# Splitting the load of the first tiles' gather indices so that the opening gathers can start sooner

A Trainium2 kernel in raw Bass, reviewed for correctness before it was run.

## The reference

~~~python
import numpy as np
import jax
import jax.numpy as jnp
def _softmax(x, axis=-1):
    return jax.nn.softmax(x, axis=axis)
def _gelu(x):
    return jax.nn.gelu(x, approximate=True)
def _silu(x):
    return jax.nn.silu(x)
def _sigmoid(x):
    return jax.nn.sigmoid(x)
def _layernorm(x, axis=-1, eps=1e-05):
    m = jnp.mean(x, axis=axis, keepdims=True)
    v = jnp.var(x, axis=axis, keepdims=True)
    return (x - m) / jnp.sqrt(v + eps)
def _scatter_add(tgt, idx, src, axis=0):
    return tgt.at[idx].add(src)
def _segment_sum(src, seg, n):
    return jax.ops.segment_sum(src, seg, n)
kernel_name = 'mk_gnn_preln_d1_gnn_r32_5e6e5a'
def setup_inputs(seed: int=0):
    np.random.seed(seed)
    _w = jnp.asarray
    def _rec_inputs():
        import jax
        import jax.numpy as jnp
        _gk = jax.random.key(seed)
        x = -0.0003713 + 1 * jax.random.normal(jax.random.fold_in(_gk, 1), (50000, 256), jnp.float32)
        src = jax.random.randint(jax.random.fold_in(_gk, 2), (25000,), 0, 50000, jnp.int32)
        dst = jnp.minimum((50000 * jax.random.uniform(jax.random.fold_in(_gk, 3), (25000,)) ** 2.0).astype(jnp.int32), 49999)
        _o = jnp.argsort(dst, stable=True)
        src = src[_o]
        dst = dst[_o]
        edge_attr_256 = -6.47781e-05 + 0.999943 * jax.random.normal(jax.random.fold_in(_gk, 12), (25000, 256), jnp.float32)
        return (x, src, dst, edge_attr_256)
    x, src, dst, edge_attr_256 = _rec_inputs()
    def _L0_gnn_setup():
        import jax, jax.numpy as jnp
        import numpy as np
        N_NODES = 50000
        N_EDGES = 25000
        DIM2 = 256
        N_TYPES = 256
        N_HEADS = 4
        TEMP = 1.0
        key = jax.random.key(seed)
        ks = jax.random.split(key, 8)
        src_embedding = jax.random.normal(ks[0], (N_NODES, DIM2), jnp.float32)
        edge_embedding = jax.random.normal(ks[1], (N_EDGES, DIM2), jnp.float32)
        src_idx = jax.random.randint(ks[2], (N_EDGES,), 0, N_NODES)
        dst_idx = jax.random.randint(ks[3], (N_EDGES,), 0, N_NODES)
        W_fc = jax.random.normal(ks[4], (N_TYPES, DIM2), jnp.float32) / np.sqrt(DIM2)
        b_fc = jnp.zeros((N_TYPES,), jnp.float32)
        Q = jax.random.normal(ks[5], (N_HEADS, N_TYPES), jnp.float32) / np.sqrt(N_TYPES)
        Wg = jax.random.normal(ks[6], (N_HEADS, N_TYPES), jnp.float32) / np.sqrt(N_TYPES)
        bg = jnp.zeros((N_HEADS,), jnp.float32)
        return {'src_embedding': src_embedding, 'edge_embedding': edge_embedding, 'W_fc': W_fc, 'b_fc': b_fc, 'Q': Q, 'Wg': Wg, 'bg': bg, 'src_idx': src_idx, 'dst_idx': dst_idx}
    _L0_gnn_all = _L0_gnn_setup()
    _L0_gnn_in = {k: v for k, v in _L0_gnn_all.items() if k in ('W_fc', 'b_fc', 'Q', 'Wg', 'bg')}
    del _L0_gnn_all
    return {'x': x, 'src': src, 'dst': dst, 'edge_attr_256': edge_attr_256, 'L0_gnn_W_fc': _L0_gnn_in['W_fc'], 'L0_gnn_b_fc': _L0_gnn_in['b_fc'], 'L0_gnn_Q': _L0_gnn_in['Q'], 'L0_gnn_Wg': _L0_gnn_in['Wg'], 'L0_gnn_bg': _L0_gnn_in['bg']}
def reference(x, src, dst, edge_attr_256, L0_gnn_W_fc, L0_gnn_b_fc, L0_gnn_Q, L0_gnn_Wg, L0_gnn_bg):
    import jax
    import jax.numpy as jnp
    def _L0_gnn_ref(src_embedding, edge_embedding, W_fc, b_fc, Q, Wg, bg, src_idx, dst_idx):
        import jax, jax.numpy as jnp
        import numpy as np
        N_NODES = 50000
        N_EDGES = 25000
        DIM2 = 256
        N_TYPES = 256
        N_HEADS = 4
        TEMP = 1.0
        msg = jax.nn.relu(src_embedding[src_idx] + edge_embedding)
        p = msg @ W_fc.T + b_fc
        scores = p @ Q.T / TEMP
        smax = jax.ops.segment_max(scores, dst_idx, num_segments=N_NODES)
        smax = jnp.where(jnp.isfinite(smax), smax, 0.0)
        w = jnp.exp(scores - smax[dst_idx])
        denom = jax.ops.segment_sum(w, dst_idx, num_segments=N_NODES)
        alpha = w / jnp.maximum(denom[dst_idx], 1e-09)
        pooled = jnp.stack([jax.ops.segment_sum(alpha[:, h:h + 1] * p, dst_idx, num_segments=N_NODES) for h in range(N_HEADS)], axis=1)
        deg = jax.ops.segment_sum(jnp.ones((p.shape[0],), p.dtype), dst_idx, num_segments=N_NODES)
        mean_p = jax.ops.segment_sum(p, dst_idx, num_segments=N_NODES) / jnp.maximum(deg, 1.0)[:, None]
        gate = jax.nn.softmax(mean_p @ Wg.T + bg, axis=-1)
        predict = jax.nn.sigmoid(jnp.einsum('nh,nht->nt', gate, pooled))
        return predict
    h = jnp.maximum(_layernorm(x, axis=-1), 0.0)
    x = x + _L0_gnn_ref(h, edge_attr_256, L0_gnn_W_fc, L0_gnn_b_fc, L0_gnn_Q, L0_gnn_Wg, L0_gnn_bg, src, dst)
    return x
_drawn_inputs = setup_inputs
def setup_inputs(seed=0):
    import zlib
    import numpy as np
    out = dict(_drawn_inputs(seed))
    spreads = {'L0_gnn_b_fc': (0.0, 0.737), 'L0_gnn_bg': (0.0, 0.8)}
    factors = {'L0_gnn_Q': 6.237, 'L0_gnn_Wg': 8.0}
    for name, (base, spread) in spreads.items():
        noise = np.random.default_rng([zlib.crc32(name.encode()), seed]).standard_normal(out[name].shape)
        drawn = base * np.exp(spread * noise) if base else spread * noise
        out[name] = jnp.asarray(drawn.astype(out[name].dtype))
    for name, factor in factors.items():
        out[name] = (out[name] * factor).astype(out[name].dtype)
    return out
~~~

## The kernel before

This version passed the check below.

Parts that the change does not touch are left out, as marked.

~~~python
from contextlib import ExitStack
import concourse.bass as bass
from concourse import mybir
F32 = mybir.dt.float32
I32 = mybir.dt.int32
ALU = mybir.AluOpType
ACT = mybir.ActivationFunctionType
AX = mybir.AxisListType
P = 128
BIG = 1.0e30
LN_EPS = 1e-5
BODY = 16
ADD_LAG, TURN_LAG, RELU_LAG, MUL_LAG, OUT_LAG = 1, 2, 3, 4, 6
def gnn_layer(nc, x, src, dst, edge_attr, w_fc, b_fc, q_w, g_w, b_g, out):
    N, D = x.shape
    E = src.shape[0]
    T = w_fc.shape[0]
    H = q_w.shape[0]
    K = 2 * H
    C = 2 * H + 1
    KD, KT = D // P, T // P
    TILES = -(-E // P)
    LAST = E - (TILES - 1) * P
    BLK = -(-TILES // P)
    TP = BLK * P
    NODES = -(-N // P)
    NP1 = NODES + 1
    PAD = 1 << 16
    SHIFT = P.bit_length() - 1
    NT = T + K
    RING = 124
    QUADS = -(-TILES // 4)
    STAGE = 8
    SPILL = TILES - RING - STAGE
    BEHIND = 12
    AHEAD_OF_PE = 36
    FIRST = 8
    TAIL = 16
    PARTS, PART = 4, 147
    COLS = PARTS * PART
    COUNT_ROW = 96
    TURNS_IN = (0, 1, 6)
    assert RING % 4 == 0 and SPILL % STAGE == 0 and SPILL <= RING and TILES % 4 == 0
    LN_GROUPS = ([(t, 1) for t in (0, 1)] + [(t, 2) for t in (2, 4, 6)] + [(t, 4) for t in range(8, TILES - 8, 4)]
                 + [(t, 2) for t in range(TILES - 8, TILES - 2, 2)] + [(t, 1) for t in (TILES - 2, TILES - 1)])
    LN_GROUP_OF = [g for g, (t0, n) in enumerate(LN_GROUPS) for _ in range(n)]
    MEASURED_IN = ([-3, -2, -1, -1, 0, 1, 2, 3, 4, 4, 5, 5] + [t - 6 for t in range(12, TILES - 8)]
                   + [TILES - 12, TILES - 11] + [t - 4 for t in range(TILES - 6, TILES - 2)]
                   + [t - 3 for t in (TILES - 2, TILES - 1)])
    COLLECTED_IN = [MEASURED_IN[t0 + n - 1] for t0, n in LN_GROUPS]
    assert len(LN_GROUP_OF) == len(MEASURED_IN) == TILES and MEASURED_IN == sorted(MEASURED_IN)
    assert all(c + 2 < t0 + 1 for c, (t0, n) in zip(COLLECTED_IN, LN_GROUPS))
    GROUP = 4
    GROUPS = -(-NODES // GROUP)
    STEPS = TILES + NODES - 1
    AHEAD = 12
    HALF = AHEAD // 2
    TURNS = STEPS // AHEAD
    NEEDS = STEPS // HALF
    WORDS = 2 * HALF
    HALVES = -(-STEPS // HALF)
    THREES = -(-(N // (GROUP * P)) // 3)
    POS = 12
    SLOTS = POS // 4
# ... lines 65 to 67 left out
    FULL = N // (GROUP * P)
    assert GROUPS == FULL + 1 and FULL % 2 == 1
    LAST_WHOLE = (N - FULL * GROUP * P) // P
    XS, YS = 4, 4
    PERIOD = 12
    ROUNDS = FULL // PERIOD
    BY_POOL = (0,)
    assert PERIOD % SLOTS == 0 and PERIOD % XS == 0 and LAST_WHOLE == 2 and N % P and FULL % PERIOD == 1
    scratch = nc.dram_tensor("p_spill", [SPILL // 4 * P, 4 * T], F32).ap()
    words_out = nc.dram_tensor("words", [P, 16], I32).ap()
    with ExitStack() as ctx:
        def sb(name, shape, dt=F32):
            return ctx.enter_context(nc.sbuf_tensor(name, shape, dt))
        def sem(name):
            return ctx.enter_context(nc.semaphore(name))
        bank = ctx.enter_context(nc.psum_tensor("bank", [P, 8, 512], F32))
        p_keep = sb("p_keep", [P, RING + STAGE, T])
        arena = sb("arena", [P, 10240])
        logits = sb("logits", [P, TP, K])
        w_all = sb("w_all", [P, KD, NT])
        bias = sb("bias", [P, NT])
        ident = sb("ident", [P, P])
        ones = sb("ones", [P, P])
        step_tile = sb("step_tile", [P, STEPS])
        rel = sb("rel", [P, STEPS])
        wgt = sb("wgt", [P, STEPS])
        dst_f = sb("dst_f", [P, BLK, P])
        idx = sb("idx", [P, TP], I32)
        spread = sb("spread", [P, AHEAD, P])
        zero = sb("zero", [P, 1])
        stats = sb("stats", [P, BODY, 6])
        mv = sb("mv", [P, BODY, 2])
        rstd = sb("rstd", [P, BODY])
        negmr = sb("negmr", [P, BODY])
        eps = sb("eps", [P, 1])
        bg_b = sb("bg_b", [P, H])
        column = sb("column", [P, P], I32)
        tab = sb("tab", [P, 48])
        tab_i = sb("tab_i", [P, 48], I32)
        next_i = sb("next_i", [P, BLK, 2], I32)
        next_f = sb("next_f", [P, BLK, 2])
        tile_f = sb("tile_f", [P, BLK])
        tile_i = sb("tile_i", [P, BLK], I32)
        node_of = sb("node_of", [P, BLK])
        node_i = sb("node_i", [P, BLK], I32)
        path = sb("path", [P, HALVES, WORDS], I32)
        path_of = path[0:1, :, :].rearrange("p t w -> p (t w)")
        few = sb("few", [P, 2 * P], I32)
        needs_of, done_of, free_of = few[0:1, :], few[32:33, :], few[64:65, :]
        o = 0
        xg = arena[:, o:o + BODY * D].rearrange("p (t d) -> p t d", d=D); o += BODY * D
        ea = arena[:, o:o + BODY * D].rearrange("p (t d) -> p t d", d=D); o += BODY * D
        u = arena[:, o:o + 4 * D].rearrange("p (t d) -> p t d", d=D); o += 4 * D
        msg_t = arena[:, o:o + 4 * D].rearrange("p (t c e) -> p t c e", c=KD, e=P); o += 4 * D
        assert o <= 10240
        RW = BLK * P
        o = XS * GROUP * D
        run = arena[:, o:o + C * RW].rearrange("p (k e) -> p k e", k=C); o += C * RW
        tot = arena[:, o:o + C * RW].rearrange("p (k e) -> p k e", k=C); o += C * RW
        joins = arena[:, o:o + RW + 1]; o += RW + 1
        neg = arena[:, o:o + RW + 1]; o += RW + 1
        in_first = arena[:, o:o + RW]; o += RW
        in_last = arena[:, o:o + RW]; o += RW
        end = arena[:, o:o + RW]; o += RW
        def small(base, o, *dims):
            n = 1
            for d in dims:
                n *= d
            flat_ = base[:, o:o + n]
            names = "abcd"[:len(dims)]
            if len(dims) > 1:
                flat_ = flat_.rearrange("p (" + " ".join(names) + ") -> p " + " ".join(names),
                                        **{k: d for k, d in zip(names[1:], dims[1:])})
            return flat_, o + n
        cm, o = small(arena, o, BLK, 2)
        one_node, o = small(arena, o, BLK)
        wc, o = small(arena, o, BLK, 2)
        cneg, o = small(arena, o, BLK, 2)
        wneg, o = small(arena, o, BLK)
        keep_cols, o = small(arena, o, BLK, 2, C)
        far_m, o = small(arena, o, BLK, 2, H)
        m_all, o = small(arena, o, BLK, 2, H)
        ex, o = small(arena, o, BLK, 2, H)
        dg, o = small(arena, o, BLK, 2)
        mn, o = small(arena, o, BLK, 2, H)
        mx, o = small(arena, o, BLK, 2)
        assert o <= 10240, o
        after_rows = logits[:, :, :].rearrange("p t k -> p (t k)")
        top = after_rows[:, 0:H * RW].rearrange("p (k e) -> p k e", k=H)
        o = H * RW
        chain = after_rows[0:C, o:o + 2 * (TP + 1)].rearrange("p (s t) -> p s t", s=2)
        chain_pads = after_rows[0:C, o:o + 2 * (TP + 1):2 * (TP + 1) - 1]; o += 2 * (TP + 1)
        own, o = small(after_rows, o, BLK, 2, C)
        far, o = small(after_rows, o, BLK, 2, C)
        far_w, o = small(after_rows, o, BLK, 2, C)
        se, o = small(after_rows, o, BLK, 2)
        gain, o = small(after_rows, o, BLK, 2, H)
        assert o <= TP * K, o
        sel_1 = after_rows[:, 0:BLK * STEPS].rearrange("p (b s) -> p b s", b=BLK)
        assert BLK * STEPS <= H * RW + 2 * (TP + 1)
        spare = spread[:, :, :].rearrange("p k n -> p (k n)")
        w_run = spare[:, 0:H * RW].rearrange("p (k e) -> p k e", k=H)
        keep_neg = spare[0:C, H * RW:H * RW + 2 * TP].rearrange("p (s t) -> p s t", s=2)
        keep_row = wgt[0:C, 0:2 * TP].rearrange("p (s t) -> p s t", s=2)
        xin = arena[:, 0:XS * GROUP * D].rearrange("p (s q d) -> p s q d", s=XS, q=GROUP)
        yout = arena[:, XS * GROUP * D:(XS + YS) * GROUP * D].rearrange("p (s q d) -> p s q d", s=YS, q=GROUP)
        tail = p_keep[:, RING - TAIL:RING, :].rearrange("p t d -> p (t d)")
        o = 0
        w_nat = tail[:, o:o + KT * D].rearrange("p (c d) -> p c d", c=KT); o += KT * D
        q_t = tail[:, o:o + KT * K].rearrange("p (c k) -> p c k", c=KT); o += KT * K
        qg = tail[0:K, o:o + T]; o += T
        b_col = tail[:, o:o + KT]; o += KT
        after = tail[:, o:o + BLK * COLS].rearrange("p (b s) -> p b s", b=BLK); o += BLK * COLS
        ended = tail[:, o:o + BLK * P].rearrange("p (b g) -> p b g", b=BLK); o += BLK * P
        change = tail[:, o:o + BLK * P].rearrange("p (b e) -> p b e", b=BLK); o += BLK * P
        count_i = tail[:, o:o + COLS].bitcast(I32); o += COLS
        src_f = tail[:, o:o + TP].rearrange("p (b e) -> p b e", b=BLK); o += TP
        src_i = tail[:, o:o + TP].rearrange("p (b e) -> p b e", b=BLK).bitcast(I32); o += TP
        dst_i = tail[:, o:o + TP].rearrange("p (b e) -> p b e", b=BLK).bitcast(I32); o += TP
        later_i = tail[:, o:o + TP].rearrange("p (b e) -> p b e", b=BLK).bitcast(I32); o += TP
        assert o <= TAIL * T, o
        o = 0
        tile_nj = tab[0:HALVES, o:o + HALF]; o += HALF
        over_k = tab[0:THREES, o:o + 3]; o += 3
        dst_0 = tab[:, o:o + 1]; o += 1
        node_nj = tab[0:HALVES, o:o + HALF]; o += HALF
        place_nj = tab[0:HALVES, o:o + HALF]; o += HALF
        slot_nj = tab[0:HALVES, o:o + HALF]; o += HALF
        kept_nj = tab[0:HALVES, o:o + HALF]; o += HALF
        need_n = tab[0:HALVES, o:o + 1]; o += 1
        done_k = tab[0:THREES, o:o + 3]; o += 3
        low_k, high_k = tab[0:THREES, o:o + 1], tab[0:THREES, o + 1:o + 2]; o += 2
        step_of = tab[:, o:o + BLK]; o += BLK
        assert o <= 48
        o = 16
        words = tab_i[:, 0:16]
        step_nj = tab_i[0:HALVES, o:o + HALF]; o += HALF
        floor_nj = tab_i[0:HALVES, o:o + HALF]; o += HALF
        end_k = tab_i[0:THREES, o:o + 3]; o += 3
        need_i = tab_i[0:HALVES, o:o + 1]; o += 1
        low_i, high_i = tab_i[0:THREES, o:o + 1], tab_i[0:THREES, o + 1:o + 2]; o += 2
        assert o <= 48
        pads_set = sem("pads_set")
        first_in, src_in, dst_in, later_in = sem("first_in"), sem("src_in"), sem("dst_in"), sem("later_in")
        w_in, b_in = sem("w_in"), sem("b_in")
        const_set = sem("const_set")
        src_f32, src_turned, idx_ready = sem("src_f32"), sem("src_turned"), sem("idx_ready")
        w_turned, qg_turned, q_t_ready = sem("w_turned"), sem("qg_turned"), sem("q_t_ready")
        wq_done, w_ready = sem("wq_done"), sem("w_ready")
        table_step, table_summed, rows_copied = sem("table_step"), sem("table_summed"), sem("rows_copied")
        words_stored, words_in = sem("words_stored"), sem("words_in")
        dve_step, pool_step = sem("dve_step"), sem("pool_step")
        gathered = [sem(f"gathered{k}") for k in range(BODY)]
        ea_in = [sem(f"ea_in{k}") for k in range(4)]
        stats_done, mv_done = sem("stats_done"), sem("mv_done")
        std_done, rstd_done, norm_ready = sem("std_done"), sem("rstd_done"), sem("norm_ready")
        ln_done, added, turned, relu_done = sem("ln_done"), sem("added"), sem("turned"), sem("relu_done")
        multiplied, p_out, padded = sem("multiplied"), sem("p_out"), sem("padded")
        spilled = [sem("spilled0"), sem("spilled1")]
        next_in = sem("next_in")
        rows_turned, rows_read = sem("rows_turned"), sem("rows_read")
        keep_ready, keep_turned, keep_set = sem("keep_ready"), sem("keep_turned"), sem("keep_set")
        ends_ready, ends_turned = sem("ends_ready"), sem("ends_turned")
        chain_ready, chain_turned = sem("chain_ready"), sem("chain_turned")
        diff_ready, exp_done = sem("diff_ready"), sem("exp_done")
        c_ready, wgt_summed, wgt_ready = sem("c_ready"), sem("wgt_summed"), sem("wgt_ready")
        spread_ready, stepped = sem("spread_ready"), sem("stepped")
        p_ready, zeroed = sem("p_ready"), sem("zeroed")
        reloaded = [sem("reloaded0"), sem("reloaded1")]
        sig_done, summed = sem("sig_done"), sem("summed")
        x_in = [sem(f"x_in{k}") for k in range(XS)]
        x_pool = [sem(f"x_pool{k}") for k in range(XS)]
        stored = [sem(f"stored{k}") for k in range(YS)]
        def rows_of(t):
            return LAST if t == TILES - 1 else P
        def x_row(t):
            return p_keep[0:rows_of(t), t, :] if t < RING else xg[0:rows_of(t), t % BODY, :]
        bound_by_shape = "the slot is below RING + STAGE and the place below POS by how the table is made"
        block = ctx.enter_context(nc.Block())
        @block.sync
        def _(sp):
            for half in range(2):
                sp.sem_inc(spilled[half], 16)
            ea_rows = edge_attr[0:(TILES - 1) * P, :].rearrange("(t p) d -> p t d", p=P)
            def load_ea(quad):
                if quad >= 4:
                    sp.wait_ge(added, 4 * quad - BODY + 4)
                to = ea[:, 4 * (quad % 4):4 * (quad % 4) + 4, :]
                if quad < QUADS - 1:
                    sp.dma_start(to, ea_rows[:, 4 * quad:4 * quad + 4, :]).then_inc(ea_in[quad % 4], 16)
                else:
                    sp.dma_start(to[:, 0:3, :], ea_rows[:, 4 * quad:4 * quad + 3, :]).then_inc(ea_in[quad % 4], 16)
                    sp.dma_start(to[0:LAST, 3, :], edge_attr[(TILES - 1) * P:E, :]).then_inc(ea_in[quad % 4], 16)
            def spill(n4):
                half = (n4 // 4) % 2
                sp.wait_ge(p_out, (RING + n4 + 4) // 2)
                sp.dma_start(scratch[n4 // 4 * P:(n4 // 4 + 1) * P, :],
                             p_keep[:, RING + 4 * half:RING + 4 * half + 4, :].rearrange("p t d -> p (t d)")
                             ).then_inc(spilled[half], 16)
            whole = (TILES - 1) * P
            def load_tiles(tile, dram, e0, done_):
                n = (whole - e0) // P - P
                sp.dma_start(tile[:, 0, :], dram[e0:e0 + P * P].rearrange("(t e) -> t e", e=P)).then_inc(done_, 16)
                sp.dma_start(tile[0:n, 1, :], dram[e0 + P * P:whole].rearrange("(t e) -> t e", e=P)).then_inc(done_, 16)
                sp.dma_start(tile[n:n + 1, 1, 0:LAST], dram[whole:E].rearrange("(t e) -> t e", t=1)).then_inc(done_, 16)
            with nc.allow_non_contiguous_dma(reason="the indices of the first tiles, turned, once"):
                sp.dma_start(idx[:, 0:FIRST], src[0:FIRST * P].rearrange("(t e) -> e t", e=P)).then_inc(first_in, 16)
            sp.wait_ge(pads_set, 1)
            load_tiles(src_i, src, 0, src_in)
            load_ea(0)
            load_ea(1)
            sp.wait_ge(pads_set, 2)
            load_tiles(dst_i, dst, 0, dst_in)
            load_ea(2)
            sp.wait_ge(pads_set, 3)
            load_tiles(later_i, dst, P, later_in)
            load_ea(3)
            sp.wait_ge(pads_set, 4)
            with nc.allow_non_contiguous_dma(reason="one node for each tile, twice, once"):
                ends_of = dst[0:whole].rearrange("(t e) -> t e", e=P)
                sp.dma_start(next_i[1:P, 0, 0:1], ends_of[0:P - 1, P - 1:P]).then_inc(next_in, 16)
                sp.dma_start(next_i[0:TILES - P, 1, 0:1], ends_of[P - 1:TILES - 1, P - 1:P]).then_inc(next_in, 16)
                sp.dma_start(next_i[0:P, 0, 1:2], ends_of[1:P + 1, 0:1]).then_inc(next_in, 16)
                sp.dma_start(next_i[0:TILES - 2 - P, 1, 1:2], ends_of[P + 1:TILES - 1, 0:1]).then_inc(next_in, 16)
                sp.dma_start(next_i[TILES - 2 - P:TILES - 1 - P, 1, 1:2],
                             dst[whole:whole + 1].rearrange("(t e) -> t e", e=1)).then_inc(next_in, 16)
            for quad in range(4, QUADS):
                if quad == 18:
                    sp.wait_ge(table_step, 40)
                    sp.dma_start(words_out, words).then_inc(words_stored, 16)
                if quad == 21:
                    sp.wait_ge(words_stored, 16)
                    with nc.allow_non_contiguous_dma(reason="words of a table, once"):
                        sp.dma_start(path[0:1, :, :], words_out[0:HALVES, 0:WORDS].rearrange("(o t) w -> o t w", o=1)
                                     ).then_inc(words_in, 16)
                        sp.dma_start(needs_of[:, 0:NEEDS], words_out[0:NEEDS, 12:13].rearrange("t o -> o t")
                                     ).then_inc(words_in, 16)
                        sp.dma_start(done_of[:, 0:THREES], words_out[0:THREES, 13:14].rearrange("t o -> o t")
                                     ).then_inc(words_in, 16)
                        sp.dma_start(free_of[:, 0:SPILL], words_out[0:SPILL, 14:15].rearrange("t o -> o t")
                                     ).then_inc(words_in, 16)
                load_ea(quad)
                n4 = 4 * quad - RING - BEHIND
                if 0 <= n4 < SPILL:
                    spill(n4)
            for n4 in range(4 * QUADS - RING - BEHIND, SPILL, 4):
                spill(n4)
            for half in range(2):
                sp.wait_ge(spilled[half], 16 + 16 * len(range(half, SPILL // 4, 2)))
            sp.wait_ge(words_in, 64)
            sp.wait_ge(c_ready, 1)
            sp.sem_inc(p_ready, RING)
            def reload(quad, half):
                steps = sp.value_load(free_of[:, bass.ds(4 * quad + 3, 1)], min_val=AHEAD + 1, max_val=STEPS + AHEAD)
                sp.wait_ge(stepped, steps)
                sp.dma_start(p_keep[:, bass.ds(4 * quad, 4), :].rearrange("p t d -> p (t d)"),
                             scratch[bass.ds(quad * P, P), :]).then_inc(reloaded[half], 16)
            reload(0, 0)
            reload(1, 1)
            sp.wait_ge(reloaded[0], 16)
            sp.sem_inc(p_ready, 4)
            with sp.Fori(1, SPILL // 8) as pair:
                reload(2 * pair, 0)
                sp.wait_ge(reloaded[1], 16 * pair)
                sp.sem_inc(p_ready, 4)
                reload(2 * pair + 1, 1)
                sp.wait_ge(reloaded[0], 16 * pair + 16)
                sp.sem_inc(p_ready, 4)
            sp.wait_ge(reloaded[1], 16 * (SPILL // 8))
            sp.sem_inc(p_ready, 4 + STAGE)
        @block.gpsimd
        def _(pool):
            pool.memset(ident[:, :], 0.0).then_inc(pool_step, 1)
            pool.wait_ge(pool_step, 1)
            pool.affine_select(out=ident[:, :], in_=ident[:, :], compare_op=ALU.not_equal, fill=1.0, base=0,
                               pattern=[[-1, P]], channel_multiplier=1).then_inc(const_set, 1)
            pool.memset(ones[:, :], 1.0).then_inc(const_set, 1)
            pool.iota(tile_i[:, :], pattern=[[P, BLK]], base=0, channel_multiplier=1).then_inc(const_set, 1)
            pool.memset(eps[:, :], LN_EPS).then_inc(const_set, 1)
            pool.memset(zero[:, :], 0.0).then_inc(const_set, 1)
            pool.iota(step_nj, pattern=[[1, HALF]], base=0, channel_multiplier=HALF).then_inc(const_set, 1)
            pool.iota(end_k, pattern=[[GROUP, 3]], base=GROUP + AHEAD, channel_multiplier=3 * GROUP).then_inc(const_set, 1)
            pool.iota(column[:, :], pattern=[[1, P]], base=0, channel_multiplier=0).then_inc(const_set, 1)
            pool.iota(count_i, pattern=[[1, COLS]], base=0, channel_multiplier=0).then_inc(const_set, 1)
            pool.memset(logits[:, TILES - 1:TP, :], 0.0).then_inc(const_set, 1)
            pool.wait_ge(first_in, 16)
            for t in range(TILES):
                k = t % BODY
                if t == FIRST:
                    pool.wait_ge(idx_ready, 1)
                if t == RING - TAIL:
                    pool.wait_ge(table_summed, PARTS + 3)
                if t >= BODY:
                    pool.wait_ge(gathered[k], 16 * (t // BODY))
                if t >= AHEAD_OF_PE:
                    pool.wait_ge(multiplied, t - AHEAD_OF_PE + 1)
                if t >= RING + BODY:
                    pool.wait_ge(ln_done, t - BODY + 1)
                pool.indirect_dma_start(out=x_row(t), out_offset=None, in_=x,
                                        in_offset=bass.IndirectOffsetOnAxis(ap=idx[0:rows_of(t), t:t + 1], axis=0),
                                        ).then_inc(gathered[k], 16)
            x_later = x[0:FULL * GROUP * P, :].rearrange("(t p) d -> p t d", p=P)
            def add_four(g0, first, more):
                for slot in range(4):
                    pool.wait_ge(sig_done, g0 + slot + 1)
                    if first or slot not in BY_POOL:
                        pool.wait_ge(x_in[slot], g0 * 4 + 16)
                    else:
                        pool.wait_ge(x_pool[slot], g0 * 4)
                    pool.tensor_tensor(yout[:, slot, :, :], yout[:, slot, :, :], xin[:, slot, :, :],
                                       ALU.add).then_inc(summed, 1)
                    if slot in more:
                        pool.wait_ge(summed, g0 + slot + 1)
                        pool.dma_start(xin[:, slot, :, :], x_later[:, bass.ds((g0 + slot + XS) * GROUP, GROUP), :]
                                       ).then_inc(x_pool[slot], 16)
            add_four(0, True, BY_POOL)
            with pool.Fori(1, FULL // 4 - 1) as four:
                add_four(four * 4, False, BY_POOL)
            add_four(FULL - FULL % 4 - 4, False, [k for k in BY_POOL if FULL - FULL % 4 + k < FULL])
            for g in range(FULL - FULL % 4, GROUPS):
                slot = g % 4
                pool.wait_ge(sig_done, g + (2 if g == FULL else 1))
                if g < FULL and slot in BY_POOL:
                    pool.wait_ge(x_pool[slot], 16 * (g // 4))
                elif g == FULL and slot in BY_POOL:
                    pool.wait_ge(x_in[slot], 48)
                else:
                    pool.wait_ge(x_in[slot], 16 * (g // 4) + 16 + (16 if g == FULL else 0))
                whole = GROUP if g < FULL else (N - g * GROUP * P) // P
                ins = pool.tensor_tensor(yout[:, slot, 0:whole, :], yout[:, slot, 0:whole, :],
                                         xin[:, slot, 0:whole, :], ALU.add)
                if g == FULL:
                    left = N % P
                    ins.then_inc(pool_step, 1)
                    pool.wait_ge(pool_step, 2)
                    ins = pool.tensor_tensor(yout[0:left, slot, whole, :], yout[0:left, slot, whole, :],
                                             xin[0:left, slot, whole, :], ALU.add)
                ins.then_inc(summed, 1)
        @block.scalar
        def _(act):
            def normalize(t):
                m, n = t % BODY, rows_of(t)
                act.wait_ge(norm_ready, LN_GROUP_OF[t] + 1)
                if t >= 4:
                    act.wait_ge(turned, t - 4 + 1)
                nc.scalar.activation(u[0:n, t % 4, :], x_row(t), ACT.Relu, bias=negmr[0:n, m:m + 1],
                                     scale=rstd[0:n, m:m + 1]).then_inc(ln_done, 1)
            def relu(t):
                n = rows_of(t)
                act.wait_ge(turned, t + 1)
                if t >= 4:
                    act.wait_ge(multiplied, t - 4 + 1)
                nc.scalar.activation(msg_t[:, t % 4, :, 0:n],
                                     bank[:, TURNS_IN[t % len(TURNS_IN)], 0:D].rearrange("p (c e) -> p c e", c=KD)[:, :, 0:n],
                                     ACT.Relu).then_inc(relu_done, 1)
            def root(g):
                (t, n), m = LN_GROUPS[g], LN_GROUPS[g][0] % BODY
                act.wait_ge(mv_done, t + n)
                nc.scalar.activation(rstd[:, m:m + n], mv[:, m:m + n, 1], ACT.Sqrt, bias=eps[:, 0:1]).then_inc(std_done, 1)
            act.dma_start(w_nat, w_fc.rearrange("(c p) d -> p c d", p=P)).then_inc(w_in, 16)
            act.dma_start(qg[0:H, :], q_w).then_inc(w_in, 16)
            act.dma_start(qg[H:K, :], g_w).then_inc(w_in, 16)
            with nc.allow_non_contiguous_dma(reason="one column of biases, once"):
                act.dma_start(b_col, b_fc.rearrange("(c p) -> p c", p=P)).then_inc(b_in, 16)
            act.dma_start(bias[:, 0:T], b_fc.rearrange("(a n) -> a n", a=1).broadcast_to([P, T])).then_inc(b_in, 16)
            act.dma_start(bg_b[:, :], b_g.rearrange("(a n) -> a n", a=1).broadcast_to([P, H])).then_inc(b_in, 16)
            def copy_rows(to, n):
                act.wait_ge(table_summed, n + 2)
                nc.scalar.activation(to, bank[:, 7, 0:to.shape[1]], ACT.Copy).then_inc(rows_copied, 1)
            act.wait_ge(const_set, 10)
            for k in range(MEASURED_IN[0], TILES + RELU_LAG):
                if 0 <= k < TILES:
                    normalize(k)
                if 0 <= k - RELU_LAG:
                    relu(k - RELU_LAG)
                for g in range(len(LN_GROUPS)):
                    if COLLECTED_IN[g] == k - 1:
                        root(g)
                if k == 34:
                    copy_rows(rel[:, 0:PART], 0)
                elif k == 38:
                    copy_rows(rel[:, PART:2 * PART], 1)
                elif k == 42:
                    copy_rows(rel[:, 2 * PART:3 * PART], 2)
                elif k == 46:
                    copy_rows(rel[:, 3 * PART:STEPS], 3)
                elif k == 50:
                    copy_rows(step_tile[:, 0:2 * PART], 4)
                elif k == 54:
                    copy_rows(step_tile[:, 2 * PART:STEPS], 5)
            x_rows = x[0:FULL * GROUP * P, :].rearrange("(t p) d -> p t d", p=P)
            def load_x(g, slot):
                act.dma_start(xin[:, slot, :, :], x_rows[:, bass.ds(g * GROUP, GROUP), :]).then_inc(x_in[slot], 16)
            act.wait_ge(ln_done, TILES)
            for g in range(XS):
                load_x(g, g)
            act.wait_ge(keep_turned, 1)
            turned_keep = bank[0:C, 5, :].rearrange("p (s t) -> p s t", s=2)
            nc.scalar.activation(keep_row, turned_keep, ACT.Copy).then_inc(keep_set, 1)
            nc.scalar.activation(keep_neg, turned_keep, ACT.Copy, scale=BIG, bias=-BIG).then_inc(keep_set, 1)
            act.wait_ge(diff_ready, 1)
            nc.scalar.activation(w_run, w_run, ACT.Exp).then_inc(exp_done, 1)
            act.wait_ge(diff_ready, 2)
            nc.scalar.activation(ex, ex, ACT.Exp).then_inc(exp_done, 1)
            act.wait_ge(diff_ready, 3)
            nc.scalar.activation(run[:, 0:H, :], run[:, 0:H, :], ACT.Exp).then_inc(exp_done, 1)
            act.wait_ge(diff_ready, 4)
            nc.scalar.activation(mn, mn, ACT.Exp).then_inc(exp_done, 1)
            def clear(z):
                nc.scalar.activation(bank[:, 2 * z:2 * z + 2, :], zero[:, 0:1].unsqueeze(2).broadcast_to([P, 2, 512]),
                                     ACT.Copy).then_inc(zeroed, 1)
            nc.scalar.activation(eps[:, 0:1], zero[:, 0:1], ACT.Sigmoid)
            act.wait_ge(rows_read, 1)
            for z in range(SLOTS):
                clear(z)
            act.wait_ge(words_in, 64)
            act.wait_ge(wgt_ready, 1)
            o_rows = out[0:FULL * GROUP * P, :].rearrange("(t p) d -> p t d", p=P)
            last_row = (FULL * GROUP + LAST_WHOLE) * P
            def load_last_x():
                slot = FULL % XS
                act.dma_start(xin[:, slot, 0:LAST_WHOLE, :],
                              x[FULL * GROUP * P:last_row, :].rearrange("(t p) d -> p t d", p=P)
                              ).then_inc(x_in[slot], 16)
                act.dma_start(xin[0:N % P, slot, LAST_WHOLE, :], x[last_row:N, :]).then_inc(x_in[slot], 16)
            def places(z, n):
                return bank[:, 2 * z:2 * z + 2, :].rearrange("p b (h t) -> p (b h) t", h=2)[:, 0:n, :]
            def sigmoid(g, k, steps):
                act.wait_ge(stepped, steps)
                nc.scalar.activation(yout[:, k % YS, :, :], places(k % SLOTS, GROUP), ACT.Sigmoid).then_inc(sig_done, 1)
            def steps_of(three):
                word = act.value_load(done_of[:, bass.ds(three, 1)], min_val=0, max_val=(1 << 30) - 1)
                return word & 1023, (word >> 10) & 1023, word >> 20
            def store(g, slot):
                act.wait_ge(summed, g + 1)
                act.dma_start(o_rows[:, bass.ds(g * GROUP, GROUP), :], yout[:, slot, :, :]).then_inc(stored[slot], 16)
            for k in range(PERIOD):
                if k % 3 == 0:
                    steps = steps_of(k // 3)
                if k >= YS:
                    act.wait_ge(stored[k % YS], 16 * (k // YS))
                sigmoid(k, k, steps[k % 3])
                act.wait_ge(sig_done, k + 1)
                clear(k % SLOTS)
                if k:
                    store(k - 1, (k - 1) % YS)
                if k + 3 >= XS and (k + 3) % XS not in BY_POOL:
                    load_x(k + 3, (k + 3) % XS)
            with act.Fori(1, ROUNDS - 1) as r:
                for k in range(PERIOD):
                    g = r * PERIOD + k
                    if k % 3 == 0:
                        steps = steps_of(r * (PERIOD // 3) + k // 3)
                    act.wait_ge(stored[k % YS], r * (16 * PERIOD // YS) + 16 * (k // YS))
                    sigmoid(g, k, steps[k % 3])
                    act.wait_ge(sig_done, g + 1)
                    clear(k % SLOTS)
                    store(g - 1, (k - 1) % YS)
                    if (k + 3) % XS not in BY_POOL:
                        load_x(g + 3, (k + 3) % XS)
            for g in range((ROUNDS - 1) * PERIOD, FULL):
                if g % 3 == 0:
                    steps = steps_of(g // 3)
                act.wait_ge(stored[g % YS], 16 * (g // YS))
                sigmoid(g, g, steps[g % 3])
                if g + SLOTS < GROUPS:
                    act.wait_ge(sig_done, g + 1)
                    clear(g % SLOTS)
                store(g - 1, (g - 1) % YS)
                if g + 3 < FULL and (g + 3) % XS not in BY_POOL:
                    load_x(g + 3, (g + 3) % XS)
                elif g + 3 == FULL:
                    load_last_x()
            slot = FULL % YS
            act.wait_ge(stored[slot], 16 * (FULL // YS))
            act.wait_ge(stepped, STEPS + AHEAD)
            last = places(FULL % SLOTS, LAST_WHOLE + 1)
            nc.scalar.activation(yout[:, slot, 0:LAST_WHOLE, :], last[:, 0:LAST_WHOLE, :], ACT.Sigmoid).then_inc(sig_done, 1)
            nc.scalar.activation(yout[0:N % P, slot, LAST_WHOLE, :], last[0:N % P, LAST_WHOLE, :],
# ... lines 547 to 714 left out
        def _(dve):
# ... lines 716 to 730 left out
            dve.wait_ge(src_turned, 1)
            v.tensor_copy(idx[:, FIRST:TP], bank[:, 6, FIRST:TP]).then_inc(idx_ready, 1)
            dve.wait_ge(w_turned, 1)
            v.tensor_copy(w_all[:, :, 0:T], bank[:, 7, :].rearrange("p (c t) -> p c t", c=KD))
# ... lines 735 to 1081 left out
_INS = ['x', 'src', 'dst', 'edge_attr_256', 'L0_gnn_W_fc', 'L0_gnn_b_fc', 'L0_gnn_Q', 'L0_gnn_Wg', 'L0_gnn_bg']
_OUTS = [((50000, 256), 'float32')]
def kernel(**inputs):
# ... lines 1085 to 1090 left out
    for name in _INS:
        a = _np.ascontiguousarray(inputs[name])
        arrays[f"in_{name}_dram"] = a
        args.append(nc.dram_tensor(f"in_{name}_dram", a.shape, _mybir.dt.from_np(a.dtype), kind="ExternalInput").ap())
    for i, (shape, dtype) in enumerate(_OUTS):
        dt = _mybir.dt.from_np(_np.dtype(dtype))
        args.append(nc.dram_tensor(f"out_{i}_dram", shape, dt, kind="ExternalOutput").ap())
# ... lines 1098 to 1101 left out
~~~

## The change

The gathers of the first eight tiles take their row numbers from `idx[:, 0:FIRST]`, which a strided, turned load brings in at the start. The change loads the column for tile 0 alone and then the other seven columns, so that the first gather need not wait for all 1024 four-byte elements. Both loads count on `first_in`: Pool issues tile 0's gather at 16 and goes on to tile 1 at 32. The later tiles still take their indices from the transposed table behind `idx_ready`.

~~~diff
--- before.py
+++ after.py
@@ -270,9 +270,10 @@
                 sp.dma_start(tile[:, 0, :], dram[e0:e0 + P * P].rearrange("(t e) -> t e", e=P)).then_inc(done_, 16)
                 sp.dma_start(tile[0:n, 1, :], dram[e0 + P * P:whole].rearrange("(t e) -> t e", e=P)).then_inc(done_, 16)
                 sp.dma_start(tile[n:n + 1, 1, 0:LAST], dram[whole:E].rearrange("(t e) -> t e", t=1)).then_inc(done_, 16)
             with nc.allow_non_contiguous_dma(reason="the indices of the first tiles, turned, once"):
-                sp.dma_start(idx[:, 0:FIRST], src[0:FIRST * P].rearrange("(t e) -> e t", e=P)).then_inc(first_in, 16)
+                sp.dma_start(idx[:, 0:1], src[0:P].rearrange("(t e) -> e t", e=P)).then_inc(first_in, 16)
+                sp.dma_start(idx[:, 1:FIRST], src[P:FIRST * P].rearrange("(t e) -> e t", e=P)).then_inc(first_in, 16)
             sp.wait_ge(pads_set, 1)
             load_tiles(src_i, src, 0, src_in)
             load_ea(0)
             load_ea(1)
@@ -352,8 +353,10 @@
             pool.memset(logits[:, TILES - 1:TP, :], 0.0).then_inc(const_set, 1)
             pool.wait_ge(first_in, 16)
             for t in range(TILES):
                 k = t % BODY
+                if t == 1:
+                    pool.wait_ge(first_in, 32)
                 if t == FIRST:
                     pool.wait_ge(idx_ready, 1)
                 if t == RING - TAIL:
                     pool.wait_ge(table_summed, PARTS + 3)
~~~

## The check

The check is the build for the chip, then a run in the instruction-level simulator with its race detector on. The run must end, and the outputs must be finite and agree with the reference within bounds. The ways it can end:

A. it passes
B. a data race: two accesses to the same memory (SBUF, PSUM or DRAM) that nothing orders, a PSUM bank conflict among them
C. a semaphore race: a wait that different increments can meet, or an increment or clear that is not ordered with a wait and can change what the wait sees
D. deadlock or hang: instructions wait on each other for ever, whether the build finds the cycle, the simulator stops, or the run times out
E. NaN or inf turns up in an output or on the way
F. wrong values: finite, but they differ from the reference by more than the check allows
G. a read of memory that was never written or still holds another tile's data, or an access out of bounds
H. the build refuses the kernel: no space, an operand or instruction that the hardware rules do not allow, or a check of the builder such as low-precision accumulation
I. the chip stops the program with an error

## The review, before the run

**`first_in`.** This is the only semaphore whose use changes. SP now issues two loads back to back, one to `idx[:, 0:1]` and one to `idx[:, 1:FIRST]`, each with `.then_inc(first_in, 16)`. SP waits on nothing between them, so both are in flight together. Pool waits `first_in, 16` before tile 0 and `first_in, 32` at `t == 1`.

The final count is right: 2 × 16 = 32, so the second wait can be met and means that both loads have landed. No visible code waits on `first_in` elsewhere. There is no hang here.

The wait at 16 is different. The Trainium skill's page on DMA says that a DMA's 16 is a sum of separate increments from engines that finish independently. It also says that two DMAs in flight on one semaphore can fill each other's count. Both loads have 128 partitions outermost on both sides, so each spreads over 16 engines with eight partitions per engine.

Fifteen increments from the first load and one from the second also make 16. Then eight partitions of `idx[:, 0:1]` may still be unwritten when tile 0's `indirect_dma_start` reads `idx[0:rows_of(t), t:t + 1]`. The same queue does not help, because nothing makes one engine wait for another.

By timing this is unlikely. An engine has 8 four-byte elements in the first load and 56 in the second, so one engine would have to run a whole second share ahead of the slowest. A race detector judges ordering and not likelihood, and here the value 16 does not name one set of increments.

**How the rest of the kernel treats this.** Before reusing a gather semaphore, Pool runs `pool.wait_ge(gathered[k], 16 * (t // BODY))`, so one gather per semaphore is in flight. `ea_in` has four semaphores, `x_in` has one per slot, and `reloaded` alternates between two. Where several loads do share one, the visible waits take the full sum: `words_in, 64` for four loads, and the extra 16 for the two loads of `load_last_x`. The old `first_in` had one load. The new wait at 16 is the only visible partial wait with two DMAs outstanding on one semaphore.

**Memory in `idx`.** Columns 0, 1–7 and `FIRST:TP` have three writers and do not overlap. Tiles 1–7 are issued after 32, so their columns are complete. Tiles from 8 on wait for `idx_ready`. The only exposed read is column 0. A detector that followed data alone would name the first load's write against tile 0's gather as a data race, but the semaphore fault is its cause.

**Shapes and build.** `src[0:P]` turned with t = 1 gives [128, 1]. `src[P:FIRST * P]` gives [128, 7], matching `idx[:, 1:8]`. Both are int32 and both stay inside `allow_non_contiguous_dma`. `next_i` already uses one-column loads of this kind. Safe.

**Gather buffers.** Tile 0 goes to `p_keep[:, 0, :]`, away from the `tail` region at slots 108–123, which stays guarded by `table_summed`. An earlier start breaks no reuse. Safe.

**Deadlock.** SP issues both loads before its first wait on `pads_set`, and Pool's new wait depends only on those loads. Safe.

**Numerics.** The arithmetic is unchanged. If the loads finish in order, the values are the same as before.

**Least trusted place.** It is `pool.wait_ge(first_in, 16)` with two loads outstanding. A semaphore of its own for the one-column load, or a wait on SP between the two, would close it. It would pass only if the detector took DMAs of one queue to complete in order. The kernel's own waits, such as those on `spilled` before reading `scratch` back on the same queue, argue against that.

Chances: A 17%, B 9%, C 69%, D 1%, E 1%, F 1%, G 1%, H 1%, I 0%.

Forecast: C.

## The result

The version failed with a semaphore race.

~~~text
SemaphoreRace: Pool (I-338) waits for semaphore $101 first_in >= 16, which can be met by SP (I-54) (incremented it to 16) and also by SP (I-55) (incremented it to 32): on hardware the wait may pass after either.
~~~

## The repair

A later version passed the same check. Against the failing version:

~~~diff
--- before.py
+++ after.py
@@ -202,18 +202,19 @@
         o = 16
         words = tab_i[:, 0:16]
         step_nj = tab_i[0:HALVES, o:o + HALF]; o += HALF
         floor_nj = tab_i[0:HALVES, o:o + HALF]; o += HALF
         end_k = tab_i[0:THREES, o:o + 3]; o += 3
         need_i = tab_i[0:HALVES, o:o + 1]; o += 1
         low_i, high_i = tab_i[0:THREES, o:o + 1], tab_i[0:THREES, o + 1:o + 2]; o += 2
         assert o <= 48
         pads_set = sem("pads_set")
+        tile_0_in = sem("tile_0_in")
         first_in, src_in, dst_in, later_in = sem("first_in"), sem("src_in"), sem("dst_in"), sem("later_in")
         w_in, b_in = sem("w_in"), sem("b_in")
         const_set = sem("const_set")
         src_f32, src_turned, idx_ready = sem("src_f32"), sem("src_turned"), sem("idx_ready")
         w_turned, qg_turned, q_t_ready = sem("w_turned"), sem("qg_turned"), sem("q_t_ready")
         wq_done, w_ready = sem("wq_done"), sem("w_ready")
         table_step, table_summed, rows_copied = sem("table_step"), sem("table_summed"), sem("rows_copied")
         words_stored, words_in = sem("words_stored"), sem("words_in")
         dve_step, pool_step = sem("dve_step"), sem("pool_step")
@@ -265,19 +266,19 @@
                              p_keep[:, RING + 4 * half:RING + 4 * half + 4, :].rearrange("p t d -> p (t d)")
                              ).then_inc(spilled[half], 16)
             whole = (TILES - 1) * P
             def load_tiles(tile, dram, e0, done_):
                 n = (whole - e0) // P - P
                 sp.dma_start(tile[:, 0, :], dram[e0:e0 + P * P].rearrange("(t e) -> t e", e=P)).then_inc(done_, 16)
                 sp.dma_start(tile[0:n, 1, :], dram[e0 + P * P:whole].rearrange("(t e) -> t e", e=P)).then_inc(done_, 16)
                 sp.dma_start(tile[n:n + 1, 1, 0:LAST], dram[whole:E].rearrange("(t e) -> t e", t=1)).then_inc(done_, 16)
             with nc.allow_non_contiguous_dma(reason="the indices of the first tiles, turned, once"):
-                sp.dma_start(idx[:, 0:1], src[0:P].rearrange("(t e) -> e t", e=P)).then_inc(first_in, 16)
+                sp.dma_start(idx[:, 0:1], src[0:P].rearrange("(t e) -> e t", e=P)).then_inc(tile_0_in, 16)
                 sp.dma_start(idx[:, 1:FIRST], src[P:FIRST * P].rearrange("(t e) -> e t", e=P)).then_inc(first_in, 16)
             sp.wait_ge(pads_set, 1)
             load_tiles(src_i, src, 0, src_in)
             load_ea(0)
             load_ea(1)
             sp.wait_ge(pads_set, 2)
             load_tiles(dst_i, dst, 0, dst_in)
             load_ea(2)
             sp.wait_ge(pads_set, 3)
@@ -345,23 +346,23 @@
             pool.memset(ones[:, :], 1.0).then_inc(const_set, 1)
             pool.iota(tile_i[:, :], pattern=[[P, BLK]], base=0, channel_multiplier=1).then_inc(const_set, 1)
             pool.memset(eps[:, :], LN_EPS).then_inc(const_set, 1)
             pool.memset(zero[:, :], 0.0).then_inc(const_set, 1)
             pool.iota(step_nj, pattern=[[1, HALF]], base=0, channel_multiplier=HALF).then_inc(const_set, 1)
             pool.iota(end_k, pattern=[[GROUP, 3]], base=GROUP + AHEAD, channel_multiplier=3 * GROUP).then_inc(const_set, 1)
             pool.iota(column[:, :], pattern=[[1, P]], base=0, channel_multiplier=0).then_inc(const_set, 1)
             pool.iota(count_i, pattern=[[1, COLS]], base=0, channel_multiplier=0).then_inc(const_set, 1)
             pool.memset(logits[:, TILES - 1:TP, :], 0.0).then_inc(const_set, 1)
-            pool.wait_ge(first_in, 16)
+            pool.wait_ge(tile_0_in, 16)
             for t in range(TILES):
                 k = t % BODY
                 if t == 1:
-                    pool.wait_ge(first_in, 32)
+                    pool.wait_ge(first_in, 16)
                 if t == FIRST:
                     pool.wait_ge(idx_ready, 1)
                 if t == RING - TAIL:
                     pool.wait_ge(table_summed, PARTS + 3)
                 if t >= BODY:
                     pool.wait_ge(gathered[k], 16 * (t // BODY))
                 if t >= AHEAD_OF_PE:
                     pool.wait_ge(multiplied, t - AHEAD_OF_PE + 1)
                 if t >= RING + BODY:
~~~

## Which parts matter

Each of these was run through the same check:

- only the part of the repair at lines 211 to 211 (from `first_in, src_in, dst_in, later_in = sem("first_in"), sem("src_in"), s`) of the failing version: failed with a semaphore race, as before
- only the part of the repair at lines 358 to 358 (from `pool.wait_ge(first_in, 32)`) of the failing version: failed with a semaphore race, as before
- the repair without its part at lines 274 to 274 (from `sp.dma_start(idx[:, 0:1], src[0:P].rearrange("(t e) -> e t", e=P)).the`) of the failing version: deadlocked ("DeadlockException: Deadlock detected! / simulate(): machine quiescent with 38 timeline(s) still parked — deadlock: /   core 0 I-1411: parked on SemWait { wait: SyncWait { sync_type: semaphore, id: 145, ant_name: Some("mv_done"), wait_mode: sem_ge_imm, wait_value: Some(1), wait_reg: None }, receive_overhead_ns: 8 }")
- the repair without its part at lines 354 to 354 (from `pool.wait_ge(first_in, 16)`) of the failing version: passed the check
- the repair without its part at lines 358 to 358 (from `pool.wait_ge(first_in, 32)`) of the failing version: deadlocked ("DeadlockException: Deadlock detected! / simulate(): machine quiescent with 37 timeline(s) still parked — deadlock: /   core 0 I-1413: parked on SemWait { wait: SyncWait { sync_type: semaphore, id: 145, ant_name: Some("mv_done"), wait_mode: sem_ge_imm, wait_value: Some(2), wait_reg: None }, receive_overhead_ns: 8 }")

## Why

**The fault.** SP issues two loads back to back, one to `idx[:, 0:1]` and one to `idx[:, 1:FIRST]`. Each ends in `.then_inc(first_in, 16)`, and SP waits on nothing between them. Pool then runs `pool.wait_ge(first_in, 16)` and issues tile 0's gather, which reads column 0 of `idx`.

In code order the first load takes `first_in` to 16 and the second to 32. These are the tool's I-54 and I-55. The only visible wait on `first_in` at 16 is the one before the gather loop, so it is I-338.

That wait is meant to mean "the first load has landed". With both loads outstanding, 16 does not name one of them, because increments of the second load can make up the count. The tool says this: the wait "can be met by SP (I-54) (incremented it to 16) and also by SP (I-55) (incremented it to 32)". The wait for 32 at `t == 1` is not named; it needs every increment of both loads. In the earlier version one load and one wait at 16 left no choice.

**What the repair does.** It gives the one-column load a semaphore of its own, `tile_0_in`. Each semaphore then has one load, and 16 is its full count. This is a cure and not a silencing, since each wait can be met only by the load whose columns it guards.

The runs of parts sort the lines:

- The declaration at 211 alone changes nothing: the same race.
- Lowering the wait at 358 to 16 alone also leaves the race. Both loads still share `first_in`.
- Without the change at 274, nothing increments `tile_0_in`. Pool stops at `pool.wait_ge(tile_0_in, 16)`, ahead of its first gather. The printed waiter wants `mv_done` at 1, which matches `root(0)` in the scalar stream, where `t + n` is 0 + 1. The lines that raise `mv_done` are left out.
- Without the change at 358, `first_in` ends at 16 while Pool waits for 32 at `t == 1`, after tile 0's gather. The printed waiter now wants 2, which matches `root(1)`, where `t + n` is 1 + 1: one tile got through.
- Without the change at 354, the check passes.

So 274 removes the ambiguity, 211 declares the semaphore that 274 names, and 358 brings the remaining wait down to the new total. The check does not need 354.

**What 354 is for.** Without it, both Pool waits are on the second load, and no visible line waits on `tile_0_in`. Tile 0 then waits for the same load as tile 1, so the purpose of the split is lost. Column 0 has no wait of its own either. With 354, tile 0 waits for exactly the load it reads.

**Not settled.** The pass without 354 shows that the checker did not object to tile 0 reading column 0 after waiting only for the later load of the same queue. The runs do not tell whether it takes loads of one queue to land in order or has some other reason. The Trainium skill's page on DMA offers a ground: an engine's semaphore write lands only after that engine's earlier writes, and both loads have 128 partitions outermost and so should use the same 16 engines. The checker's own rule is not shown.

## On a chip

It could do harm: the Trainium skill's page "DMA: Bandwidth & Descriptors" says that two DMAs in flight on one semaphore can meet a wait early, and reports stale partitions seen on trn2 in one test program. Here 15 increments of the first load and one of the second would release tile 0's gather with some partitions of column 0 possibly still unwritten, so that it could fetch rows by meaningless indices. That needs one engine to finish its second share before another finishes its first, and this kernel was not run on a chip.

## The review in hindsight

The review named the cause and the letter. The deciding step was to treat 16 as a sum over engines, "Fifteen increments from the first load and one from the second also make 16", and then to see that this was "the only visible partial wait with two DMAs outstanding on one semaphore".

Two points are not settled by the runs. It wrote that the version "would pass only if the detector took DMAs of one queue to complete in order", and that a detector following data "would name the first load's write against tile 0's gather as a data race". The run without the part at 354 passed although no visible line waits for the column-0 load, but there Pool waits for the full count of the later load on a semaphore that only this load raises. So it does not show what a data check alone would make of the wait at 16 in the failing version. The objection to the shared semaphore is a separate matter. The DMA page's rule on strongly ordered increments, with both loads on 16 engines, covers a wait for the later load's full count and not the shared wait at 16.

The suggested repair, "A semaphore of its own for the one-column load", leaves out that the wait at `t == 1` must also fall to 16. The run without that line deadlocked. The other suggestion, a wait on SP between the two loads, is not run.

## What to carry to other kernels

When one DMA is split in two so that a consumer can start on the first piece, give each piece its own semaphore. A wait for part of the total, with both pieces in flight on one semaphore, can be met by increments of either. After moving an increment to another semaphore, recount every wait on the old one and on the new one: here a wait left at the old total deadlocked, and so did a wait on a semaphore that nothing raised.
